# A change to a kernel

A Trainium2 kernel in Tile for eight cores. Each change is traced through the code before it is run; then its result is given, and at the end why.

## The inputs

From the reference program:

~~~python
kernel_name = 'mk_cond_resid_d2_seqx_r2_6880ef'
~~~

The reference program's inputs, by name, type and shape, before any split over the cores:

~~~text
x: bfloat16 [2, 2048, 512]
cond_1024: bfloat16 [2, 512]
L0_cond_W1: bfloat16 [512, 512]
L0_cond_b1: bfloat16 [512]
L0_cond_W2: bfloat16 [512, 512]
L0_cond_b2: bfloat16 [512]
L1_cond_W_z: bfloat16 [512, 512]
L1_cond_U_z: bfloat16 [512, 512]
L1_cond_C_z: bfloat16 [512, 512]
L1_cond_b_z: bfloat16 [512]
L1_cond_W_r: bfloat16 [512, 512]
L1_cond_U_r: bfloat16 [512, 512]
L1_cond_C_r: bfloat16 [512, 512]
L1_cond_b_r: bfloat16 [512]
L1_cond_W: bfloat16 [512, 512]
L1_cond_U: bfloat16 [512, 512]
L1_cond_C: bfloat16 [512, 512]
L1_cond_b: bfloat16 [512]
~~~

## The kernel

This version passes the check below.

~~~python
from concourse import mybir, bass
from concourse.libnrt import PhysicalAddress, get_dma_mask_from_physical, logical_to_physical_core_id
from concourse.masks import make_identity
AF = mybir.ActivationFunctionType
ALU = mybir.AluOpType
F32 = mybir.dt.float32
F16 = mybir.dt.float16
B16 = mybir.dt.bfloat16
GROUPS = [list(range(8))]
NSWEEP = 8
L = 4
TOL = 2.0**-6
def input_shard_spec():
    return {}
def _to_rank0(arm):
    rank = arm.logical % 8
    dst = logical_to_physical_core_id(arm.logical - rank, arm.node_id_4)
    mask = get_dma_mask_from_physical(arm.pa.phys, dst)
    return rank, PhysicalAddress.from_phys(dst, node_id=arm.node_id_4), mask
def kernel(tc, ins, outs):
    nc = tc.nc
    out = outs[0]
    pid = nc.partition_id()
    with tc.sbuf_pool(name="const", bufs=1) as cp, tc.sbuf_pool(name="work", bufs=3) as wp, tc.psum_pool(
        name="ps", bufs=1
    ) as pp:
        def bank(i, shape, dt=F32):
            return pp.tile(shape, dt, name=f"bank{i}", tag=f"b{i}")
        E_ = mybir.EngineType
        cond = cp.tile([2, 512], B16, name="cond")
        braw = cp.tile([8, 128], B16, name="braw")
        braw2 = cp.tile([12, 128], B16, name="braw2")
        w1 = cp.tile([128, 4, 512], B16, name="w1")
        w2 = cp.tile([128, 4, 512], B16, name="w2")
        xs = cp.tile([128, 4, 512], B16, name="xs")
        bias_names = ["L0_cond_b1", "L0_cond_b2", "L1_cond_b_r", "L1_cond_b", "L1_cond_b_z"]
        W, U, CC, P, vme, v2 = {}, {}, {}, {}, {}, {}
        suffix = {"r": "_r", "h": "", "z": "_z"}
        for g in ("z", "h", "r"):
            W[g] = cp.tile([128, 4, 512], B16, name=f"W{g}")
            CC[g] = cp.tile([128, 4, 512], B16, name=f"C{g}")
            U[g] = cp.tile([128, 4, 512], B16, name=f"U{g}")
            P[g] = cp.tile([128, 4, 2, 4, 64], B16, name=f"P{g}")
        idx = (pid % 2) * 4 + pid // 2
        xv = ins["x"].rearrange("b (q p j) f -> (b q) p (j f)", q=4, p=128)
        with tc.manual_schedule(engines={E_.SP}):
            def bias(i):
                dst = braw[4 * i : 4 * i + 4, :] if i < 2 else braw2[4 * i - 8 : 4 * i - 4, :]
                nc.sync.dma_start(out=dst, in_=ins[bias_names[i]].rearrange("(m p) -> m p", p=128))
            def mat(t, nm, lo=0, hi=4):
                nc.sync.dma_start(out=t[:, lo:hi, :], in_=ins[nm].rearrange("(o p) i -> p o i", p=128)[:, lo:hi, :])
            mat(w1, "L0_cond_W1", 0, 2)
            nc.sync.dma_start(out=cond[:], in_=ins["cond_1024"][:, :])
            bias(0)
            mat(w1, "L0_cond_W1", 2, 4)
            bias(1)
            mat(w2, "L0_cond_W2")
            nc.sync.dma_start(out=xs[:].rearrange("p j f -> p (j f)"), in_=xv[bass.ds(idx, 1), :, :].rearrange("a p f -> (a p) f"))
            mat(W["z"], "L1_cond_W_z")
            for i in (4, 3, 2):
                bias(i)
            for t, g, nm in ((CC, "z", "C_z"), (W, "h", "W"), (CC, "h", "C"), (W, "r", "W_r"), (CC, "r", "C_r"), (U, "r", "U_r"), (U, "z", "U_z"), (U, "h", "U")):
                mat(t[g], f"L1_cond_{nm}")
        warm = cp.tile([128, 1], F32, name="warm")
        ident = cp.tile([128, 128], B16, name="ident")
        AxT = cp.tile([128, 2, 4, 66], F16, name="AxT")
        BxT = cp.tile([128, 2, 4, 66], F16, name="BxT")
        Ax = [AxT[:, s] for s in range(2)]
        Bx = [BxT[:, s] for s in range(2)]
        carr = [cp.tile([128, 10, 4], F16, name=f"carr{k}") for k in range(NSWEEP - 1)]
        csend = [cp.tile([128, 4], F16, name=f"csend{k}") for k in range(NSWEEP - 1)]
        bsel = pid % 2
        ops = []
        def at(t, fn, *args):
            ops.append((t, len(ops), fn, args))
        def emit_ops():
            with tc.manual_schedule(engines={E_.PE, E_.Activation, E_.DVE, E_.Pool}):
                for _, _, fn, args in sorted(ops, key=lambda o: o[:2]):
                    fn(*args)
            ops.clear()
        def small(nm, dt=F32, shape=(128, 4, 2)):
            return cp.tile(list(shape), dt, name=nm)
        cT, bT = small("cT", B16), small("bT", F32, (128, 5, 4))
        hpre, hsg, h1 = small("hpre"), small("hsg"), small("h1", B16)
        gpre, gate2, gme = small("gpre"), small("gate2"), small("gme", F32, (128, 4))
        nvz = small("nvz", F32, (128, 4))
        w1T = cp.tile([128, 4, 512], B16, name="w1T")
        w2T = cp.tile([128, 4, 512], B16, name="w2T")
        pst = {}
        def start_dmas():
            make_identity(nc, ident[:])
            nc.gpsimd.memset(AxT[:], 0.0)
            nc.gpsimd.memset(BxT[:], 0.0)
            for t in carr:
                nc.gpsimd.memset(t[:, 0:2, :], 0.0)
            nc.vector.memset(warm[:], 0.0)
            nc.scalar.activation(warm[:], warm[:], AF.Sigmoid)
        def pe_warm(n, bi=7):
            p_ = bank(bi, [128, 128])
            for i in range(n):
                nc.tensor.matmul(p_[:], ident[:], ident[:], start=True, stop=True)
        def pe_cond():
            ps = pst["cond"] = bank(6, [128, 512], B16)
            for k in range(4):
                nc.tensor.transpose(ps[:, 2 * k : 2 * k + 2], cond[:, k * 128 : (k + 1) * 128], ident[:2, :2])
        def pe_bias(late):
            src = braw2 if late else braw
            n = 12 if late else 8
            if late:
                pst["cond"] = bank(6, [128, 512], B16)
            nc.tensor.transpose(pst["cond"][:, 8 : 8 + n], src[:], ident[:n, :n])
        def dve_cond():
            nc.vector.tensor_copy(cT[:].rearrange("p a b -> p (a b)"), pst["cond"][:, 0:8])
        def dve_bias(late):
            dst = bT[:, 2:5, :] if late else bT[:, 0:2, :]
            n = 12 if late else 8
            nc.vector.tensor_copy(dst.rearrange("p a b -> p (a b)"), pst["cond"][:, 8 : 8 + n])
        def pe_tr(w, o, bi):
            p_ = pst["tr"] = bank(bi, [128, 512], B16)
            for i in range(4):
                nc.tensor.transpose(p_[:, i * 128 : (i + 1) * 128], w[:, o, i * 128 : (i + 1) * 128], ident[:])
        def ev_tr(wt_, o):
            dst = wt_[:, :, o * 128 : (o + 1) * 128]
            src = pst["tr"][:].rearrange("p (i c) -> p i c", i=4)
            if o % 2:
                nc.scalar.copy(dst, src)
            else:
                nc.vector.tensor_copy(dst, src)
        def small_mm(wt_, rhs, key, bi, ms=range(4)):
            if 0 in ms:
                pst[key] = bank(bi, [128, 8])
            p_ = pst[key]
            for m in ms:
                for k in range(4):
                    nc.tensor.matmul(p_[:, 2 * m : 2 * m + 2], wt_[:, k, m * 128 : (m + 1) * 128], rhs[:, k, :], start=(k == 0), stop=(k == 3))
        def biased(o, key, row):
            nc.vector.tensor_tensor(o[:], pst[key][:].rearrange("p (m b) -> p m b", b=2), bT[:, row, :].unsqueeze(2).to_broadcast([128, 4, 2]), op=ALU.add)
        def gate_h():
            biased(hpre, "h", 0)
            nc.scalar.activation(hsg[:], hpre[:], AF.Sigmoid)
            nc.vector.tensor_mul(h1[:], hsg[:], hpre[:])
        def gate_g():
            biased(gpre, "g", 1)
            nc.scalar.activation(gate2[:], gpre[:], AF.Sigmoid)
            nc.vector.tensor_scalar_add(gate2[:], gate2[:], 2.0)
            nc.vector.tensor_copy(gme[:].unsqueeze(2), gate2[:, :, bass.ds(bsel, 1)])
        x1t = cp.tile([128, 4, 512], F32, name="x1t")
        gbc = cp.tile([128, 512], F32, name="gbc")
        identf = cp.tile([128, 128], F32, name="identf")
        x1b = cp.tile([128, 4, 512], B16, name="x1b")
        def pe_x(m):
            p_ = pst["x", m] = bank((4, 5, 0, 1)[m], [128, 512], B16)
            for j in range(4):
                nc.tensor.transpose(p_[:, j * 128 : (j + 1) * 128], xs[:, j, m * 128 : (m + 1) * 128], ident[:])
        def ev_x1b(m):
            if m % 2:
                nc.scalar.activation(x1b[:, m, :], pst["x", m][:], AF.Copy, scale=gme[:, m : m + 1])
            else:
                nc.vector.tensor_scalar(x1b[:, m, :], pst["x", m][:], gme[:, m : m + 1], None, op0=ALU.mult)
        def pe_gbc():
            p_ = pst["gbc"] = bank(6, [128, 512])
            for m in range(4):
                nc.tensor.transpose(p_[:, m * 128 : (m + 1) * 128], gme[:, m : m + 1].to_broadcast([128, 128]), identf[:])
        def act_gbc():
            nc.scalar.copy(gbc[:], pst["gbc"][:])
        def pool_x1t(j, h):
            sl = slice(h * 256, (h + 1) * 256)
            nc.gpsimd.tensor_mul(x1t[:, j, sl], xs[:, j, sl], gbc[:, sl])
        izc = cp.tile([128, 4, 512], F16, name="izc")
        ihh = cp.tile([128, 4, 512], F16, name="ihh")
        def v_of(g):
            v2[g], vme[g] = small(f"v2{g}"), small(f"vme{g}", F32, (128, 4))
            biased(v2[g], g, {"r": 2, "h": 3, "z": 4}[g])
            nc.vector.tensor_copy(vme[g][:].unsqueeze(2), v2[g][:, :, bass.ds(bsel, 1)])
            if g == "z":
                nc.vector.tensor_scalar_mul(nvz[:], vme[g][:], -1.0)
        def pe_p(g, m, bi):
            p_ = pst[g, m] = bank(bi, [128, 512])
            for k in range(4):
                nc.tensor.matmul(p_[:], W[g][:, k, m * 128 : (m + 1) * 128], x1b[:, k, :], start=(k == 0), stop=(k == 3))
        def ev_p(g, m, vec):
            dst = P[g][:, :, :, m, :]
            src = pst[g, m][:].rearrange("p (j s c) -> p j s c", j=4, s=2)
            if vec:
                nc.vector.tensor_scalar(dst, src, vme[g][:, m : m + 1], None, op0=ALU.add)
            else:
                nc.scalar.activation(dst, src, AF.Identity, bias=vme[g][:, m : m + 1])
        def act_iz(m):
            nc.scalar.activation(izc[:, m, :], pst["z", m][:], AF.Sigmoid, scale=-1.0, bias=nvz[:, m : m + 1])
        def act_ih(m):
            nc.scalar.activation(ihh[:, m, :], pst["h", m][:], AF.Tanh, bias=vme["h"][:, m : m + 1])
        def pool_ia(m):
            a2 = wp.tile([128, 2, 128], F16, name="ia")
            zv = izc[:, m, :].rearrange("p (a e t) -> p a e t", a=2, e=2)
            nc.gpsimd.tensor_mul(a2[:], zv[:, :, 0, :], zv[:, :, 1, :])
            nc.gpsimd.tensor_mul(
                AxT[:, :, m, 2:66],
                a2[:, 0].rearrange("p (s c) -> p s c", s=2),
                a2[:, 1].rearrange("p (s c) -> p s c", s=2),
            )
        iq = [cp.tile([128, 512], F16, name=f"iq{m}") for m in range(4)]
        def init_uq(ms):
            u_ = {m: wp.tile([128, 512], F16, name="iu") for m in ms}
            for m in ms:
                nc.vector.tensor_mul(u_[m][:], izc[:, m, :], ihh[:, m, :])
            for m in ms:
                nc.vector.tensor_sub(iq[m][:], ihh[:, m, :], u_[m][:])
        def dve_rec(ms):
            t1, q_ = {}, iq
            prev = {m: iq[m][:, 0:128] for m in ms}
            for j in range(1, 4):
                for m in ms:
                    t1[m] = wp.tile([128, 128], F16, name="it")
                    nc.vector.tensor_mul(t1[m][:], izc[:, m, j * 128 : (j + 1) * 128], prev[m])
                for m in ms:
                    if j < 3:
                        t2 = wp.tile([128, 128], F16, name="iv")
                        nc.vector.tensor_add(t2[:], t1[m][:], q_[m][:, j * 128 : (j + 1) * 128])
                        prev[m] = t2[:]
                    else:
                        nc.vector.tensor_add(
                            BxT[:, :, m, 2:66],
                            t1[m][:].rearrange("p (s c) -> p s c", s=2),
                            q_[m][:, j * 128 :].rearrange("p (s c) -> p s c", s=2),
                        )
        S = [[cp.tile([128, 266], F16, name=f"S{s}{i}") for i in range(2)] for s in range(2)]
        def starts(s, i):
            return S[s][i][:, 0:264].rearrange("p (m c) -> p m c", m=4)[:, :, 2:66]
        def ends(s, i):
            return S[s][i][:, 2:266].rearrange("p (m c) -> p m c", m=4)[:, :, 64:65]
        every = cp.tile([128, 8, 4, 512], B16, name="every")
        cnt = cp.tile([128, 4], F16, name="cnt")
        chk = cp.tile([128, 8, 4], F16, name="chk")
        ones = cp.tile([128, 1], F16, name="ones")
        flag = cp.tile([1, 1], mybir.dt.int32, name="flag")
        hfin = izc[:].rearrange("p j (m t) -> p j m t", m=4)
        identh = cp.tile([128, 128], F16, name="identh")
        yt = w2T
        NCAR = len(carr)
        carry_inc = {}
        with tc.collective(
            replica_groups=GROUPS, shared_outs=[t[:, 2:10, :] for t in carr], sems=NCAR
        ) as cc:
            def send_carry(sw, nxt):
                if sw < NCAR:
                    nc.gpsimd.tensor_copy(csend[sw][:].unsqueeze(2), ends(1, nxt))
                    inc = cc.remote_dma_broadcast_einops(carr[sw][:, 2:10, :], csend[sw][:], remote_sem=cc.sems[sw], repeat="R p f -> S p R f")
                    carry_inc[sw] = inc
            def wait_carry(sw):
                cc.wait_inc(cc.sems[sw], carry_inc[sw], acquire=[carr[sw][:, 2:10, :]])
            def scan(s, h, nxt):
                lo, hi = HALF[h]
                f = lambda t: t[:, lo:hi].rearrange("p m c -> p (m c)")
                nc.vector.tensor_tensor_scan(S[s][nxt][:, 1 + lo * 66 : 1 + hi * 66], f(Ax[s]), f(Bx[s]), 0.0, op0=ALU.mult, op1=ALU.add)
                if s == 0:
                    nc.gpsimd.tensor_copy(Bx[1][:, lo:hi, 1:2], ends(0, nxt)[:, lo:hi])
            HALF = ((0, 2), (2, 4))
            at(-0.9, start_dmas)
            at(0.0, nc.gpsimd.memset, cnt[:], 0.0)
            at(0.0, nc.gpsimd.memset, ones[:], 1.0)
            at(0.0, pe_warm, 14)
            at(2.3, pe_cond)
            at(2.6, dve_cond)
            at(4.6, pe_bias, False)
            at(4.75, dve_bias, False)
            at(9.7, pe_bias, True)
            at(9.75, dve_bias, True)
            for o in range(4):
                at(2.5 + 0.4 * o, pe_tr, w1, o, o % 4)
                at(2.8 + 0.4 * o, ev_tr, w1T, o)
                at(3.4 + 0.4 * o, small_mm, w1T, cT, "h", 7, (o,))
                at(4.21 + 0.4 * o, pe_tr, w2, o, o % 4)
                at(4.51 + 0.4 * o, ev_tr, w2T, o)
                at(6.4 + 0.1 * o, small_mm, w2T, h1, "g", 7, (o,))
            at(5.45, pe_warm, 8, 6)
            at(6.72, pe_warm, 5, 6)
            at(5.0, gate_h)
            at(6.9, gate_g)
            at(0.0, nc.scalar.copy, identh[:], ident[:])
            at(0.0, nc.scalar.copy, identf[:], ident[:])
            for m in range(4):
                at(6.85 + 0.25 * m, pe_x, m)
                at(7.3 + 0.25 * m, ev_x1b, m)
            for gi, (g, tv) in enumerate((("z", 9.8), ("h", 13.2), ("r", 15.0))):
                t0 = 8.6 + gi * 4.4
                at(tv, small_mm, CC[g], cT, g, 6)
                at(tv + 0.1, v_of, g)
                for m in range(4):
                    e = t0 + 1.05 * (m + 1)
                    at(e - 1.0, pe_p, g, m, (2, 3, 7, 4, 5, 0, 1)[(gi * 4 + m) % 7])
                    if g == "z":
                        at(max(e, t0 + 1.3) + 0.1 + 0.1 * m, act_iz, m)
                        at(max(e, t0 + 1.3) + 0.2 + 0.1 * m, ev_p, g, m, True)
                        at(max(e, t0 + 1.3) + 0.8 + 0.1 * m, pool_ia, m)
                    elif g == "h":
                        at(e + 0.2, act_ih, m)
                        at(e + 0.8, ev_p, g, m, False)
                        if m < 2:
                            at(e + 1.0, init_uq, (m,))
                        elif m == 3:
                            at(e + 1.5, init_uq, (2, 3))
                        if m % 2:
                            at(e + 1.6, dve_rec, (m - 1, m))
                            for s in range(2):
                                at(e + 1.61 + 3.0 * s * (m == 1) + 0.01 * s, scan, s, m // 2, 1)
                    else:
                        at(e + 0.2, ev_p, g, m, False)
            at(99.0, send_carry, 0, 1)
            emit_ops()
            def mm(p_, g, rhs, with_p):
                if with_p is not None:
                    nc.tensor.matmul(p_[:].rearrange("p m c -> p (m c)"), ident[:], with_p.rearrange("p m c -> p (m c)"), start=True, stop=False)
                for m in range(4):
                    for k in range(4):
                        nc.tensor.matmul(
                            p_[:, m, :], U[g][:, k, m * 128 : (m + 1) * 128], rhs[:, k, :],
                            start=(with_p is None and k == 0), stop=(k == 3 and (m == 3 or with_p is None)),
                        )
            def wt(nm, dt=F16):
                return wp.tile([128, 4, 64], dt, name=nm)
            def pe_piece(j):
                p_ = pst["y"] = bank(6 + j % 2, [128, 512], F16)
                for m in range(4):
                    nc.tensor.transpose(p_[:, m * 128 : (m + 1) * 128], hfin[:, j, m, :], identh[:])
            def dve_piece(j):
                nc.vector.tensor_add(yt[:, j, :], pst["y"][:], x1t[:, j, :])
            def send_piece(j):
                for arm in tc.SwitchCoreId([E_.Pool], n=128):
                    rank, pa, mask = _to_rank0(arm)
                    if rank == 0:
                        if j == 0:
                            co.wait_entry_barrier(synchronizes=[every[:], chk[:]])
                        else:
                            total = 0
                            for src in range(1, 8):
                                phys = logical_to_physical_core_id(arm.logical + src, arm.node_id_4)
                                total += bin(get_dma_mask_from_physical(phys, arm.pa.phys)).count("1")
                            co.wait_inc(co.sems[j - 1], total, acquire=[every[:, 1:8, j - 1, :]])
                    elif j < 4:
                        co.remote_dma(
                            every[:, rank, j, :], yt[:, j, :], remote_sem=co.sems[j],
                            pid=pa.pnc, routing_id=pa.rid, dma_engine_mask=mask,
                        )
            T = 3.7
            offs = ((0.0, 0.66, 1.72), (1.19, 2.38, 3.04))
            st = [starts(s, 1) for s in range(2)]
            A = [None, None]
            tl = [{}, {}]
            def mm_half(s, g, rhs, j, add=True):
                ps_ = [bank(2 * s + h, [128, 2, 64]) for h in range(2)]
                for h, (lo, hi) in enumerate(HALF if add else ()):
                    nc.tensor.matmul(ps_[h][:].rearrange("p m c -> p (m c)"), ident[:], P[g][:, j, s, lo:hi].rearrange("p m c -> p (m c)"), start=True, stop=False)
                for k0, k1 in HALF:
                    for h, (lo, hi) in enumerate(HALF):
                        for m in range(lo, hi):
                            for k in range(k0, k1):
                                nc.tensor.matmul(ps_[h][:, m - lo, :], U[g][:, k, m * 128 : (m + 1) * 128], rhs[:, k, :], start=(not add and k == 0 and m == lo), stop=(k == 3 and m == hi - 1))
                return ps_
            def pe_r(s, j):
                tl[s]["pr"] = mm_half(s, "r", st[s], j, s == 0)
                tl[s]["r"], tl[s]["rp"] = wt(f"r{s}"), wt(f"rp{s}")
                if s == 1:
                    tl[s]["ra"] = wt(f"ra{s}", F32)
            def dve_ra(s, h, j):
                lo, hi = HALF[h]
                nc.vector.tensor_add(tl[s]["ra"][:, lo:hi], tl[s]["pr"][h][:], P["r"][:, j, s, lo:hi])
            def act_r(s, h):
                lo, hi = HALF[h]
                nc.scalar.activation(tl[s]["r"][:, lo:hi], tl[s]["ra"][:, lo:hi] if s else tl[s]["pr"][h][:], AF.Sigmoid)
            def dve_r(s, h):
                lo, hi = HALF[h]
                nc.vector.tensor_mul(tl[s]["rp"][:, lo:hi], tl[s]["r"][:, lo:hi], st[s][:, lo:hi])
            def pe_z(s, j):
                pz = tl[s]["pz"] = bank(4 + s, [128, 4, 64])
                mm(pz, "z", st[s], P["z"][:, j, s] if s else None)
                tl[s]["zc"] = wt(f"zc{s}")
                tl[s]["za"] = pz if s else wt(f"za{s}", F32)
            def dve_za(s, j):
                nc.vector.tensor_add(tl[s]["za"][:], tl[s]["pz"][:], P["z"][:, j, s])
            def act_zc(s):
                nc.scalar.activation(tl[s]["zc"][:], tl[s]["za"][:], AF.Sigmoid, scale=-1.0)
            def pool_a(s, j):
                zc = tl[s]["zc"]
                if j == 0:
                    A[s] = zc[:]
                elif j == 3:
                    nc.gpsimd.tensor_mul(Ax[s][:, :, 2:66], A[s], zc[:])
                else:
                    An = wt(f"A{s}")
                    nc.gpsimd.tensor_mul(An[:], A[s], zc[:])
                    A[s] = An[:]
            def pool_ap(s, cur):
                tl[s]["ap"] = wt(f"ap{s}")
                nc.gpsimd.tensor_mul(tl[s]["ap"][:], A[s], starts(s, cur))
            def pool_w(s):
                tl[s]["w"] = wt(f"w{s}")
                nc.gpsimd.tensor_sub(tl[s]["w"][:], st[s], tl[s]["ap"][:])
            def pe_h(s, j):
                tl[s]["ph"] = mm_half(s, "h", tl[s]["rp"], j)
                tl[s].update(hh=wt(f"hh{s}"), d=wt(f"d{s}"), zd=wt(f"zd{s}"))
            def act_h(s, h):
                lo, hi = HALF[h]
                nc.scalar.activation(tl[s]["hh"][:, lo:hi], tl[s]["ph"][h][:], AF.Tanh)
            def dve_d(s, h, off):
                lo, hi = HALF[h]
                src = tl[s]["w"] if off else st[s]
                nc.vector.tensor_sub(tl[s]["d"][:, lo:hi], src[:, lo:hi], tl[s]["hh"][:, lo:hi])
            def dve_zd(s, h):
                lo, hi = HALF[h]
                nc.vector.tensor_mul(tl[s]["zd"][:, lo:hi], tl[s]["zc"][:, lo:hi], tl[s]["d"][:, lo:hi])
            def dve_pn(s, h, j, last):
                lo, hi = HALF[h]
                if h == 0:
                    tl[s]["pn"] = hfin[:, j, :, s * 64 : (s + 1) * 64] if last else wt(f"pn{s}")[:]
                nc.vector.tensor_add(tl[s]["pn"][:, lo:hi], tl[s]["hh"][:, lo:hi], tl[s]["zd"][:, lo:hi])
                if h == 1:
                    st[s] = tl[s]["pn"]
            def pool_carry(sw):
                wait_carry(sw - 1)
                nc.gpsimd.tensor_copy(
                    Bx[0][:, :, 1:2].rearrange("p m o -> p (m o)"),
                    carr[sw - 1][:, bass.ds(pid, 1), :].rearrange("p o m -> p (o m)"),
                )
            def dve_b(s, h):
                lo, hi = HALF[h]
                nc.vector.tensor_add(Bx[s][:, lo:hi, 2:66], tl[s]["hh"][:, lo:hi], tl[s]["zd"][:, lo:hi])
            def dve_scan(s, h, nxt):
                lo, hi = HALF[h]
                f = lambda t: t[:, lo:hi].rearrange("p m c -> p (m c)")
                nc.vector.tensor_tensor_scan(S[s][nxt][:, 1 + lo * 66 : 1 + hi * 66], f(Ax[s]), f(Bx[s]), 0.0, op0=ALU.mult, op1=ALU.add)
                if s == 0:
                    nc.gpsimd.tensor_copy(Bx[1][:, lo:hi, 1:2], ends(0, nxt)[:, lo:hi])
                if h == 1:
                    st[s] = starts(s, nxt)
            at(4 * T + 0.25, pe_gbc)
            at(4 * T + 1.15, act_gbc)
            for i in range(8):
                at((i // 4 + 1) * (4 * T + 0.5) + 1.3 + 0.7 * (i % 4), pool_x1t, i // 2, i % 2)
            chke = {}
            def accepted(eng, col, a, b, shape):
                d, q, e = (wp.tile(shape, F16, name=f"ck{col}{i}") for i in range(3))
                eng.tensor_sub(d[:], a, b)
                eng.tensor_mul(q[:], d[:], d[:])
                eng.tensor_scalar(e[:], q[:], TOL * TOL, None, op0=ALU.is_le)
                chke[col] = e
            def count(col):
                e = chke[col]
                with nc.allow_low_precision("counts up to 256 are exact in fp16"):
                    nc.vector.tensor_reduce(
                        cnt[:, col : col + 1], e[:], axis=mybir.AxisListType.XY if len(e.shape) == 3 else mybir.AxisListType.X, op=ALU.add
                    )
            def check_stream(eng, s, cur):
                nxt_start = S[s][cur][:, 2:266].rearrange("p (m c) -> p m c", m=4)[:, :, 1:65]
                accepted(eng, s, hfin[:, 3, :, s * 64 : (s + 1) * 64], nxt_start, [128, 4, 64])
            def check_carry(cur):
                got = carr[NSWEEP - 2][:, bass.ds(pid, 1), :].rearrange("p o m -> p (o m)")
                accepted(nc.gpsimd, 2, got, starts(0, cur)[:, :, 0:1].rearrange("p m o -> p (m o)"), [128, 4])
            chk_inc = []
            def send_check():
                chk_inc.append(co.remote_dma_broadcast_einops(chk[:], cnt[:], remote_sem=co.sems[4], repeat="R p f -> S p R f"))
            def wait_check():
                co.wait_inc(co.sems[4], chk_inc[0], acquire=[chk[:]])
            def verdict():
                tot = wp.tile([128, 1], F32, name="tot")
                bad = wp.tile([128, 1], F16, name="bad")
                nc.vector.tensor_reduce(tot[:], chk[:], axis=mybir.AxisListType.XY, op=ALU.add)
                nc.vector.tensor_scalar(bad[:], tot[:], 8 * (2 * 256 + 4) - 0.5, None, op0=ALU.is_lt)
                p_ = bank(0, [128, 1])
                nc.tensor.matmul(p_[0:1, :], bad[:], ones[:], start=True, stop=True)
                nc.vector.tensor_copy(flag[:], p_[0:1, :])
            def plan(sw):
                last = sw == NSWEEP - 1
                cur, nxt = sw % 2, (sw + 1) % 2
                for j in range(L):
                    base = ((sw - 1) * L + j) * T + (sw - 1) * 0.5
                    end = j == L - 1 and not last
                    for s in range(2):
                        tr, tz, th = (base + o for o in offs[s])
                        at(tr, pe_r, s, j)
                        at(tz, pe_z, s, j)
                        at(th, pe_h, s, j)
                        ra = 0.0 if s == 0 else 0.38
                        for h in range(2):
                            if s == 1:
                                at(tr + 0.60 + 0.19 * h, dve_ra, s, h, j)
                            at(tr + 0.73 + ra + (0.33 if s else 0.16) * h, act_r, s, h)
                            at(tr + 1.10 + ra + (0.28 if s else 0.14) * h, dve_r, s, h)
                            at(th + 0.73 + 0.16 * h, act_h, s, h)
                            at(th + 1.02 + 0.14 * h, dve_d, s, h, end)
                            at(th + 1.30 + 0.14 * h, dve_zd, s, h)
                        za = tz + (0.73 if s == 0 else 0.40)
                        if s == 0:
                            at(za, dve_za, s, j)
                        at(za + 0.47, act_zc, s)
                        if not last:
                            at(za + 0.80, pool_a, s, j)
                            if j == L - 2:
                                at(za + 0.81, pool_ap, s, cur)
                            if j == L - 1:
                                at(tr + 0.01, pool_w, s)
                        for h in range(2):
                            if end:
                                at(th + 1.58 + 0.14 * h, dve_b, s, h)
                                at(th + 1.73 + 0.2 * h, dve_scan, s, h, nxt)
                            else:
                                at(th + 1.58 + 0.14 * h, dve_pn, s, h, j, last)
                        if end:
                            if s == 0:
                                at(base + 0.9, pool_carry, sw)
                            else:
                                at(th + 2.0, send_carry, sw, nxt)
                    if last:
                        at(base + T + 1.7, pe_piece, j)
                        at(base + T + 2.2, dve_piece, j)
                        at(base + T + 2.9, send_piece, j)
                        if j == L - 1:
                            at(base + 1.0, check_carry, cur)
                            at(base + 2.0, count, 2)
                            at(base + 3.7, check_stream, nc.gpsimd, 0, cur)
                            at(base + T + 2.3, check_stream, nc.vector, 1, cur)
                            at(base + T + 2.4, count, 0)
                            at(base + T + 2.5, count, 1)
                            at(base + T + 3.0, send_check)
                            at(base + T + 3.1, send_piece, L)
                            at(base + T + 5.9, wait_check)
                            at(base + T + 6.0, verdict)
            for sw in range(1, NSWEEP - 1):
                plan(sw)
            at((NSWEEP - 2) * (L * T + 0.5) + 3.0, wait_carry, NSWEEP - 2)
            emit_ops()
        with tc.collective(replica_groups=GROUPS, shared_outs=[every[:], chk[:]], sems=5) as co:
            plan(NSWEEP - 1)
            emit_ops()
        ov = out.rearrange("b (q p j) f -> b q p j f", q=4, p=128)
        for arm in tc.SwitchCoreId([E_.SP], n=128):
            if arm.logical % 8:
                continue
            for j in range(4):
                nc.sync.dma_start(out=ov[0, 0, :, j, :], in_=yt[:, j, :])
                ev = every[:, :, j, :].rearrange("p (q b) f -> p q b f", b=2)
                nc.sync.dma_start(out=ov[0, 1:4, :, j, :].rearrange("q p f -> p q f"), in_=ev[:, 1:4, 0, :])
                nc.sync.dma_start(out=ov[1, :, :, j, :].rearrange("q p f -> p q f"), in_=ev[:, :, 1, :])
        fail = nc.values_load(flag[0:1, 0:1], min_val=0, max_val=128)
        xblk = ins["x"].rearrange("b (n p) f -> (b n) p f", p=128)
        oblk = out.rearrange("b (n p) f -> (b n) p f", p=128)
        with tc.If(fail > 0), tc.sbuf_pool(name="fb", bufs=1) as fb:
            hs = fb.tile([128, 4, 2], F32, name="hs")
            h16 = fb.tile([128, 4, 2], F16, name="h16")
            nc.vector.memset(hs[:], 0.0)
            nc.vector.memset(h16[:], 0.0)
            xf = fb.tile([128, 128, 4, 2], F32, name="xf")
            xh = fb.tile([128, 4, 2, 128], B16, name="xh")
            yb = fb.tile([128, 128, 4, 2], B16, name="yb")
            PB = {"r": fb.tile([128, 128, 4, 2], F32, name="PBr")}
            for i, g in enumerate(("z", "h")):
                PB[g] = x1t[:, 2 * i : 2 * i + 2, :].rearrange("p a (t m b) -> p (a t) m b", m=4, b=2)
            with tc.For_i(0, 16, 1) as tb:
                for b in range(2):
                    xb = fb.tile([128, 512], B16, name=f"xb{b}")
                    nc.sync.dma_start(out=xb[:], in_=xblk[bass.ds(tb + 16 * b, 1), :, :].rearrange("a p f -> (a p) f"))
                    p_ = bank(4 + b, [128, 512], B16)
                    for m in range(4):
                        sl = slice(m * 128, (m + 1) * 128)
                        nc.tensor.transpose(p_[:, sl], xb[:, sl], ident[:])
                        nc.vector.tensor_scalar(xf[:, :, m, b], p_[:, sl], gate2[:, m, b : b + 1], None, op0=ALU.mult)
                        nc.vector.tensor_copy(xh[:, m, b, :], xf[:, :, m, b])
                for g in P:
                    for m in range(4):
                        p_ = bank(m, [128, 256])
                        for k in range(4):
                            nc.tensor.matmul(p_[:], W[g][:, k, m * 128 : (m + 1) * 128], xh[:, k].rearrange("p b t -> p (b t)"), start=(k == 0), stop=(k == 3))
                        for b in range(2):
                            nc.vector.tensor_scalar(PB[g][:, :, m, b], p_[:, b * 128 : (b + 1) * 128], v2[g][:, m, b : b + 1], None, op0=ALU.add)
                with tc.For_i(0, 128, 1) as t:
                    def pre(g, rhs, bi):
                        p_ = bank(bi, [128, 4, 2])
                        for m in range(4):
                            for k in range(4):
                                nc.tensor.matmul(p_[:, m, :], U[g][:, k, m * 128 : (m + 1) * 128], rhs[:, k, :], start=(k == 0), stop=(k == 3))
                        a_ = fb.tile([128, 4, 2], F32, name=f"a{g}")
                        nc.vector.tensor_add(a_[:].unsqueeze(1), p_[:].unsqueeze(1), PB[g][:, bass.ds(t, 1), :, :])
                        return a_
                    rr, rp, zc, hh, dd = (fb.tile([128, 4, 2], F16 if i == 1 else F32, name=f"f{i}") for i in range(5))
                    nc.scalar.activation(rr[:], pre("r", h16, 0)[:], AF.Sigmoid)
                    nc.vector.tensor_mul(rp[:], rr[:], hs[:])
                    nc.scalar.activation(zc[:], pre("z", h16, 1)[:], AF.Sigmoid, scale=-1.0)
                    nc.scalar.activation(hh[:], pre("h", rp, 2)[:], AF.Tanh)
                    nc.vector.tensor_sub(dd[:], hs[:], hh[:])
                    nc.vector.tensor_mul(dd[:], dd[:], zc[:])
                    nc.vector.tensor_add(hs[:], hh[:], dd[:])
                    nc.vector.tensor_copy(h16[:], hs[:])
                    nc.vector.tensor_add(yb[:, bass.ds(t, 1), :, :], hs[:].unsqueeze(1), xf[:, bass.ds(t, 1), :, :])
                for b in range(2):
                    p_ = bank(6 + b, [128, 512], B16)
                    for m in range(4):
                        nc.tensor.transpose(p_[:, m * 128 : (m + 1) * 128], yb[:, :, m, b], ident[:])
                    yo = fb.tile([128, 512], B16, name=f"yo{b}")
                    nc.vector.tensor_copy(yo[:], p_[:])
                    nc.sync.dma_start(out=oblk[bass.ds(tb + 16 * b, 1), :, :].rearrange("a p f -> (a p) f"), in_=yo[:])
~~~

## The check

Each version is built for the chip and then run in the instruction-level simulator with its race detector on. The run must end, and the outputs must be finite and agree with the reference within bounds. A version can fail by a data race, a semaphore race, a deadlock, NaN or inf, wrong values, a read of memory that it has not written, or a refusal by the build. The simulator fills memory that was never written with NaN and refuses most reads of bytes that still belong to an earlier tile. Tile gives a tile its slot at its first write; tiles of one tag take their slots in the order in which the code first writes them, while other ready work may be reordered; a deadlock over slots is found when the kernel is built.

## Change 1, to the kernel above

~~~diff
--- before.py
+++ after.py
@@ -307,15 +307,31 @@
                         at(e + 0.2, ev_p, g, m, False)
             at(99.0, send_carry, 0, 1)
             emit_ops()
-            def mm(p_, g, rhs, with_p):
-                if with_p is not None:
-                    nc.tensor.matmul(p_[:].rearrange("p m c -> p (m c)"), ident[:], with_p.rearrange("p m c -> p (m c)"), start=True, stop=False)
+            ps = {}
+            def fill(s, g, j, hs):
+                flat = lambda t: t.rearrange("p m c -> p (m c)")
+                if g == "z":
+                    ps[s, g] = bank(4 + s, [128, 4, 64])
+                    nc.vector.tensor_copy(flat(ps[s, g][:]), flat(P[g][:, j, s]))
+                    return
+                if 0 in hs:
+                    ps[s, g] = [bank(2 * s + h, [128, 2, 64]) for h in range(2)]
+                for h in hs:
+                    lo, hi = HALF[h]
+                    nc.scalar.copy(flat(ps[s, g][h][:]), flat(P[g][:, j, s, lo:hi]))
+            def mm_z(s, rhs, j):
+                p_ = ps.pop((s, "z"), None)
+                fresh = p_ is None
+                if fresh:
+                    p_ = bank(4 + s, [128, 4, 64])
+                    nc.tensor.matmul(p_[:].rearrange("p m c -> p (m c)"), ident[:], P["z"][:, j, s].rearrange("p m c -> p (m c)"), start=True, stop=False)
                 for m in range(4):
                     for k in range(4):
                         nc.tensor.matmul(
-                            p_[:, m, :], U[g][:, k, m * 128 : (m + 1) * 128], rhs[:, k, :],
-                            start=(with_p is None and k == 0), stop=(k == 3 and (m == 3 or with_p is None)),
+                            p_[:, m, :], U["z"][:, k, m * 128 : (m + 1) * 128], rhs[:, k, :],
+                            start=False, stop=(k == 3 and m == 3), skip_group_check=not fresh,
                         )
+                return p_
             def wt(nm, dt=F16):
                 return wp.tile([128, 4, 64], dt, name=nm)
             def pe_piece(j):
@@ -341,44 +357,40 @@
                             every[:, rank, j, :], yt[:, j, :], remote_sem=co.sems[j],
                             pid=pa.pnc, routing_id=pa.rid, dma_engine_mask=mask,
                         )
-            T = 3.7
-            offs = ((0.0, 0.66, 1.72), (1.19, 2.38, 3.04))
+            T = 3.44
             st = [starts(s, 1) for s in range(2)]
             A = [None, None]
             tl = [{}, {}]
-            def mm_half(s, g, rhs, j, add=True):
-                ps_ = [bank(2 * s + h, [128, 2, 64]) for h in range(2)]
-                for h, (lo, hi) in enumerate(HALF if add else ()):
-                    nc.tensor.matmul(ps_[h][:].rearrange("p m c -> p (m c)"), ident[:], P[g][:, j, s, lo:hi].rearrange("p m c -> p (m c)"), start=True, stop=False)
+            def mm_half(s, g, rhs, j):
+                ps_ = ps.pop((s, g), None)
+                fresh = ps_ is None
+                if fresh:
+                    ps_ = [bank(2 * s + h, [128, 2, 64]) for h in range(2)]
+                    for h, (lo, hi) in enumerate(HALF):
+                        nc.tensor.matmul(ps_[h][:].rearrange("p m c -> p (m c)"), ident[:], P[g][:, j, s, lo:hi].rearrange("p m c -> p (m c)"), start=True, stop=False)
                 for k0, k1 in HALF:
                     for h, (lo, hi) in enumerate(HALF):
                         for m in range(lo, hi):
                             for k in range(k0, k1):
-                                nc.tensor.matmul(ps_[h][:, m - lo, :], U[g][:, k, m * 128 : (m + 1) * 128], rhs[:, k, :], start=(not add and k == 0 and m == lo), stop=(k == 3 and m == hi - 1))
+                                nc.tensor.matmul(
+                                    ps_[h][:, m - lo, :], U[g][:, k, m * 128 : (m + 1) * 128], rhs[:, k, :],
+                                    start=False, stop=(k == 3 and m == hi - 1), skip_group_check=not fresh,
+                                )
                 return ps_
             def pe_r(s, j):
-                tl[s]["pr"] = mm_half(s, "r", st[s], j, s == 0)
+                tl[s]["pr"] = mm_half(s, "r", st[s], j)
                 tl[s]["r"], tl[s]["rp"] = wt(f"r{s}"), wt(f"rp{s}")
-                if s == 1:
-                    tl[s]["ra"] = wt(f"ra{s}", F32)
-            def dve_ra(s, h, j):
-                lo, hi = HALF[h]
-                nc.vector.tensor_add(tl[s]["ra"][:, lo:hi], tl[s]["pr"][h][:], P["r"][:, j, s, lo:hi])
             def act_r(s, h):
                 lo, hi = HALF[h]
-                nc.scalar.activation(tl[s]["r"][:, lo:hi], tl[s]["ra"][:, lo:hi] if s else tl[s]["pr"][h][:], AF.Sigmoid)
+                nc.scalar.activation(tl[s]["r"][:, lo:hi], tl[s]["pr"][h][:], AF.Sigmoid)
             def dve_r(s, h):
                 lo, hi = HALF[h]
                 nc.vector.tensor_mul(tl[s]["rp"][:, lo:hi], tl[s]["r"][:, lo:hi], st[s][:, lo:hi])
             def pe_z(s, j):
-                pz = tl[s]["pz"] = bank(4 + s, [128, 4, 64])
-                mm(pz, "z", st[s], P["z"][:, j, s] if s else None)
+                tl[s]["pz"] = mm_z(s, st[s], j)
                 tl[s]["zc"] = wt(f"zc{s}")
-                tl[s]["za"] = pz if s else wt(f"za{s}", F32)
-            def dve_za(s, j):
-                nc.vector.tensor_add(tl[s]["za"][:], tl[s]["pz"][:], P["z"][:, j, s])
             def act_zc(s):
-                nc.scalar.activation(tl[s]["zc"][:], tl[s]["za"][:], AF.Sigmoid, scale=-1.0)
+                nc.scalar.activation(tl[s]["zc"][:], tl[s]["pz"][:], AF.Sigmoid, scale=-1.0)
             def pool_a(s, j):
                 zc = tl[s]["zc"]
                 if j == 0:
@@ -474,41 +486,39 @@
                 for j in range(L):
                     base = ((sw - 1) * L + j) * T + (sw - 1) * 0.5
                     end = j == L - 1 and not last
+                    jn = (j + 1) % L
                     for s in range(2):
-                        tr, tz, th = (base + o for o in offs[s])
-                        at(tr, pe_r, s, j)
-                        at(tz, pe_z, s, j)
-                        at(th, pe_h, s, j)
-                        ra = 0.0 if s == 0 else 0.38
+                        hb = base + s * T / 2
+                        at(hb, pe_r, s, j)
+                        at(hb + 0.53, pe_z, s, j)
+                        at(hb + 1.06, pe_h, s, j)
+                        at(hb + 1.26, act_zc, s)
                         for h in range(2):
-                            if s == 1:
-                                at(tr + 0.60 + 0.19 * h, dve_ra, s, h, j)
-                            at(tr + 0.73 + ra + (0.33 if s else 0.16) * h, act_r, s, h)
-                            at(tr + 1.10 + ra + (0.28 if s else 0.14) * h, dve_r, s, h)
-                            at(th + 0.73 + 0.16 * h, act_h, s, h)
-                            at(th + 1.02 + 0.14 * h, dve_d, s, h, end)
-                            at(th + 1.30 + 0.14 * h, dve_zd, s, h)
-                        za = tz + (0.73 if s == 0 else 0.40)
-                        if s == 0:
-                            at(za, dve_za, s, j)
-                        at(za + 0.47, act_zc, s)
+                            at(hb + 0.60 + 0.16 * h, act_r, s, h)
+                            at(hb + 0.95 + 0.13 * h, dve_r, s, h)
+                            at(hb + 1.79 + 0.16 * h, act_h, s, h)
+                            at(hb + 2.09 + 0.14 * h, dve_d, s, h, end)
+                            at(hb + 2.37 + 0.14 * h, dve_zd, s, h)
+                            if end:
+                                at(hb + 2.93 + 0.13 * h, dve_b, s, h)
+                                at(hb + 3.07 + 0.20 * h, dve_scan, s, h, nxt)
+                            else:
+                                at(hb + 2.93 + 0.13 * h, dve_pn, s, h, j, last)
+                            if not (last and j == L - 1):
+                                at(hb + 2.11 + 0.53 * h, fill, s, "r", jn, (h,))
+                        if not (last and j == L - 1):
+                            at(hb + (3.4 if end else 3.2), fill, s, "z", jn, ())
                         if not last:
-                            at(za + 0.80, pool_a, s, j)
+                            at(hb + 1.55, pool_a, s, j)
                             if j == L - 2:
-                                at(za + 0.81, pool_ap, s, cur)
+                                at(hb + 2.19, pool_ap, s, cur)
                             if j == L - 1:
-                                at(tr + 0.01, pool_w, s)
-                        for h in range(2):
-                            if end:
-                                at(th + 1.58 + 0.14 * h, dve_b, s, h)
-                                at(th + 1.73 + 0.2 * h, dve_scan, s, h, nxt)
-                            else:
-                                at(th + 1.58 + 0.14 * h, dve_pn, s, h, j, last)
+                                at(base + (1.1 if s == 0 else 2.33), pool_w, s)
                         if end:
                             if s == 0:
-                                at(base + 0.9, pool_carry, sw)
+                                at(base + 1.5, pool_carry, sw)
                             else:
-                                at(th + 2.0, send_carry, sw, nxt)
+                                at(hb + 3.5, send_carry, sw, nxt)
                     if last:
                         at(base + T + 1.7, pe_piece, j)
                         at(base + T + 2.2, dve_piece, j)
~~~

### Trace

1. Hunks in the diff's order.
   - `mm` becomes `mm_z`. A dict `ps` and a function `fill` are added. `fill` writes `P` into PSUM: banks 4+s by VectorE for z, banks 2s+h by ScalarE for r. Later matmuls use `start=False` with `skip_group_check=not fresh`.
   - `T` goes from 3.7 to 3.44 and `offs` goes away.
   - `mm_half` pops a filled pair or seeds one through `ident`. The tiles `ra` and `za` and their adds are removed.
   - `act_r` and `act_zc` now read PSUM directly.
   - `plan` gets new times from `hb = base + s * T / 2`. `fill`, `pool_carry`, `pool_w`, `pool_ap` and `send_carry` are placed anew.

2. Operands of `fill`. `bank(4 + s, [128, 4, 64])` and `bank(2 * s + h, [128, 2, 64])` default to F32. The outputs are 4-byte words in PSUM from VectorE and ScalarE, which the Trainium skill's PSUM page allows. `P[g][:, j, s]` is [128, 4, 64] and `P[g][:, j, s, lo:hi]` is [128, 2, 64], so both flatten to matching sizes. The name `ps` inside `pe_cond` is local there. Legal.

3. Do matmuls without `start` add to the engine-written seed, or overwrite it? The Trainium skill's PSUM page says ScalarE and VectorE leave the written-bits alone, and that a matmul without the first flag adds only where the bit is set.
   - Bank 4+s: the first `mm_z` finds nothing to pop. Its `ident` matmul with `start=True` covers all 256 columns and sets their bits. No later matmul with `start=True` touches banks 4 and 5 during the sweeps, so each later fill is added to.
   - Banks 2s+h: `fill` is called only for "r" and "z", so `pe_h` always pops None and is fresh. Its `ident` matmul sets all 128 columns of each bank just before the next r fill.
   
   `pe_gbc` and `pe_piece` use banks 6 and 7. The seed survives in every trip.

4. Is each fill matched by one pop?
   - First trip, sw=1 j=0: `pe_r` and `pe_z` are fresh. The fills at hb+2.11 and hb+2.64 (r) and hb+3.2 (z) take jn=1. The next `pe_r` is at hb+3.44.
   - At j=3, jn=0 and z is filled at hb+3.4. The next sweep's `pe_r` is at hb+3.94.
   - Sweep 6 leaves entries that `plan(7)` pops after its own sort.
   - At the last j of sweep 7 the guard skips the fill, so nothing remains.
   
   Bank readers come first: `act_h` at hb+1.79 and hb+1.95 precedes the r fills, and `act_zc` at hb+1.26 precedes the z fill. The single slots do not cross.

5. Next is the order inside one half-step. `emit_ops` runs `sorted(ops, key=lambda o: o[:2])` and calls `fn(*args)`, so a smaller time is traced first. From the new lines, relative to hb:
   - `pe_r` 0; `pe_z` 0.53.
   - `act_r` 0.60 and 0.76.
   - `dve_r`: `at(hb + 0.95 + 0.13 * h, dve_r, s, h)` gives 0.95 and 1.08.
   - `pe_h`: `at(hb + 1.06, pe_h, s, j)`.
   
   So the sequence is `dve_r` h=0, then `pe_h`, then `dve_r` h=1. Does `pe_h` need the second half by then?

6. `pe_h` calls `mm_half(s, "h", tl[s]["rp"], j)`. Its loop takes `for k0, k1 in HALF`, so k runs 0, 1 and then 2, 3. It passes `rhs[:, k, :]` as the moving operand.
   
   `dve_r` writes `tl[s]["rp"][:, lo:hi]`: h=0 covers rows 0:2 of the middle axis and h=1 covers 2:4. No other line writes `rp`, and `pe_r` takes a new `wt(f"rp{s}")` in every trip.
   
   The k=2 and k=3 matmuls are therefore traced while only 0:2 of this tile has been written.

7. Could dependency tracking put the write first anyway? Dependencies come from the traced accesses. With the read traced before the write, the edge between `pe_h` and `dve_r` h=1 is write-after-read, so the write waits for the matmuls. The late write cannot feed them. The two accesses are ordered, so this is not a data race.

8. Numbers for the first meeting: sw=1, j=0, s=0, base=0. `pe_h` is at 1.06 and `dve_r(0, 1)` at 1.08. Tag `rp0` has three slots in `wp` and this is its first tile. Its 256 fp16 elements per partition are written only in 0:128. Elements 128:256 have never been written and hold the NaN fill.
   
   Stream 1 repeats it at hb=1.72: 2.78 against 2.80. A middle trip (sw=4, j=1) has the same offsets. From the fourth tile of the tag onward, the unwritten half would hold bytes of an earlier tile.

9. Did the old times avoid this? Stream 0 had `pe_h` at 1.72 and the last `dve_r` at 1.24. Stream 1 had `pe_h` at 1.85 after its `pe_r` and the last `dve_r` at 1.10+0.38+0.28=1.76. Both halves came first there. The inversion comes from the new constants.

10. Remaining order.
    - `act_zc` 1.26 is before `pool_a` 1.55, `pool_ap` 2.19 and `dve_zd` 2.37.
    - At j=3, `pool_w` is at base+1.1 for s=0 and at hb+0.61 for s=1, both before `dve_d` at hb+2.09.
    - `dve_pn` at 2.93 and 3.06 precedes the next `pe_r` at 3.44.
    - At a sweep end `dve_scan` at 3.07 and 3.27 sets `st` before 3.94.
    
    These hold.

11. Carries. `send_carry` is at hb+3.5, which is base+5.22 for s=1. The next sweep's `pool_carry` is at base+3.94+1.5=base+5.44, so `carry_inc` exists. The last send is at 81.62+1.72+3.5=86.84 and the last `wait_carry` at 6*14.26+3.0=88.56. Held.

12. Weighing. The PSUM seeding, the riskiest-looking part, closes through the `ident` matmul that leaves the bits set. The fault that stands is `pe_h` traced 0.02 before the `dve_r` that writes half of its operand. It occurs in the first half-step, on every schedule. The cause is a read of never-written bytes of `rp0`. The forecast is failure by an unwritten read, with NaN the nearest other label.

Verdict before the run: it reads memory that it has not written, or goes out of bounds (chance of passing: 3 in 100).

### Result

The version read memory that it had not written, or went out of bounds.

~~~text
concourse.bass_interp.WorkerFailure: Worker process crashed during simulation: 1 (exit code 1), 2 (exit code 1), 3 (exit code 1), 4 (exit code 1), 5 (exit code 1), 6 (exit code 1), 7 (exit code 1), 8 (exit code 1)
Worker 1 raised RuntimeError: Attempt to read data for sbuf tensor rp0_621 (id: 108) accessed memory that's uninitialized
(The other workers' errors are in this exception's `raised`, and on stderr.)
~~~

## Trying a fix

Steps 5 to 8 found this fault: the uninitialized `rp0_621` is the `rp0` tile whose second half `pe_h` reads at 1.06. A repair must trace each `dve_r` half before the matmuls that read it; moving `pe_h` past 1.08 covers both streams and keeps the PE order.

~~~diff
--- before.py
+++ after.py
@@ -492,5 +492,5 @@
                         at(hb, pe_r, s, j)
                         at(hb + 0.53, pe_z, s, j)
-                        at(hb + 1.06, pe_h, s, j)
+                        at(hb + 1.10, pe_h, s, j)
                         at(hb + 1.26, act_zc, s)
                         for h in range(2):
~~~

At 1.10 `pe_h` follows the `dve_r` halves at 0.95 and 1.08, and still precedes `act_zc` at 1.26, `act_h` at 1.79 and the other stream's `pe_r` at 1.72. No tile or count changes. The risk is a hidden fault: the failed run stopped before any seeded matmul, so the `fill` path has not been exercised. The bits left by the `ident` matmuls should make it add, which makes a pass likely. Chance of passing: 85 in 100.

The patched version passed the check.

The pass confirms that tracing both `dve_r` halves before `pe_h` ends the unwritten read. The seeded matmuls, which the failing run had not reached, also ran in the simulator; the patched version was not run on a chip. The patch cures the fault and gives up no part of the change, because the k=2, 3 matmuls need the second half anyway. Giving the second `dve_r` half a time before `pe_h` would serve too.

## Why change 1 failed

The rule comes from the code and the message: in Tile, outside a `For_i` body and a `tile_critical` section, a read of a tile traced ahead of its write cannot receive that write, and the simulator refuses a plain matmul's read of unwritten bytes. The old offsets had put both halves first.

A chip would be harmed too (not run): the program itself places the matmuls before the write, so they would multiply whatever bytes the slot held and spoil the candidate state.

The trace in hindsight. The forecast before the run was right, and for the right cause. Steps 5 and 6 decided it.

Step 11 is false where it says "The next sweep's `pool_carry` is at base+3.94+1.5=base+5.44". `pool_carry` is placed only under `if end`, so j=3: from the sending sweep's j=3 base that is 4*3.44+0.5+1.5=15.76, against the send at 5.22. Its conclusion stands with more room; 86.84 and 88.56 recount.

The times in steps 4, 5, 8, 9 and 10 recount. Step 3's seeding rests on the written-bits rule; the failing run stopped earlier, but the patched version keeps that seeding and passed, which settles it for the simulator only.

To carry over. When a retimed Tile schedule decides the trace order and a producer writes in halves a tile whose consumer reads both, compare the consumer's time with the last half's time, not the first's, for each stream.
